# Image network: attention, directional sweeps, patch Fourier convolution and selective scan

A Trainium2 kernel in Tile, and a series of changes to it. Each change is traced through the code, then its result is given.

The printed part centres on `attention`: a convolution phase writes normalised queries to the DRAM tile `qm` and keeps keys and values on chip, and then `tc.If` selects `attend` or `attend_shifted`. `attend` walks 32 query chunks of 512 columns; in each chunk four row groups of TensorE, offset by `LEAD`, build score banks of five passes each, exponentials go into the four `x` tiles that earlier held the image, and `sums` multiplies a finished group by `v` one group later. `attend_shifted` does the same work with a row maximum subtracted, and `Shift.steps` finds the maximum for the next chunk while the present one runs. `moving` loads each chunk's queries into one of two `mq` tiles. `InOrder` chains the instructions of an engine in code order, and pool slots and tracked reads and writes order the rest.

## The inputs

The reference program's inputs, by name, type and shape:

~~~text
x: float32 [1, 48, 128, 128]
L0_conv_qkv_w: float32 [144, 48]
L0_conv_dw_w: float32 [144, 1, 3, 3]
L0_conv_proj_w: float32 [48, 48]
L0_conv_temperature: float32 [1, 1, 1]
L1_conv_down_w: float32 [48, 48, 5]
L1_conv_down_b: float32 [48]
L1_conv_right_w: float32 [48, 48, 5]
L1_conv_right_b: float32 [48]
L1_conv_left_w: float32 [48, 48, 5]
L1_conv_left_b: float32 [48]
L2_conv_w_hidden: float32 [288, 48, 1, 1]
L2_conv_b_hidden: float32 [288]
L2_conv_w_dw: float32 [288, 1, 3, 3]
L2_conv_b_dw: float32 [288]
L2_conv_gamma: float32 [96]
L2_conv_beta: float32 [96]
L2_conv_w_out: float32 [48, 96, 1, 1]
L2_conv_b_out: float32 [48]
L3_conv_A_log: float32 [192, 192]
L3_conv_D_param: float32 [192]
L3_conv_W_B: float32 [192, 192]
L3_conv_b_B: float32 [192]
L3_conv_W_C: float32 [192, 192]
L3_conv_b_C: float32 [192]
L3_conv_W_dt: float32 [192, 192]
L3_conv_b_dt: float32 [192]
~~~

## The kernel

This version passes the check below. Parts that the changes do not touch are left out, as marked.

~~~python
from contextlib import ExitStack
import numpy as np
import concourse.bass as bass
import concourse.tile as tile
from concourse import mybir
from concourse._compat import with_exitstack
F32 = mybir.dt.float32
F16 = mybir.dt.float16
F32R = mybir.dt.float32r
AF = mybir.ActivationFunctionType
ALU = mybir.AluOpType
AX = mybir.AxisListType
PSUM = bass.MemoryType.PSUM
C = 48
H = W = 128
N = H * W
CH = 512
GAP = 49
SIGMOID_1 = 0.7310585786300049
class InOrder:
    def __init__(self, tc, engine):
        self.tc, self.engine, self.last = tc, engine, None
    def __getattr__(self, name):
        method = getattr(self.engine, name)
        def issue(*args, **kwargs):
            ins = method(*args, **kwargs).ins
            if self.last is not None:
                self.tc.add_manual_dep(
# ... lines 29 to 37 left out
def group_stats(nc, pool, psum, st, gmat, name="gn_ps"):
    M = gmat.shape[1]
    mv = pool.tile([M, 2], F32, name="gn_mv")
    nc.vector.bn_aggr(mv, st)
    pm = psum.tile([M, 1], F32, name=name)
    nc.tensor.matmul(pm, lhsT=gmat, rhs=mv[:, 0:1], start=True, stop=True)
    mean = pool.tile([M, 1], F32, name="gn_mean")
    nc.vector.tensor_copy(mean, pm)
    dev = pool.tile([M, 1], F32, name="gn_dev")
    nc.vector.tensor_sub(dev, mv[:, 0:1], mean)
    var = pool.tile([M, 1], F32, name="gn_var")
    nc.vector.scalar_tensor_tensor(var, dev, dev, mv[:, 1:2], ALU.mult, ALU.add)
    pv = psum.tile([M, 1], F32, name=name)
    nc.tensor.matmul(pv, lhsT=gmat, rhs=var, start=True, stop=True)
    std = pool.tile([M, 1], F32, name="gn_std")
    nc.vector.tensor_scalar_add(std, pv, 1e-5)
    nc.scalar.activation(std, std, AF.Sqrt)
    rstd = pool.tile([M, 1], F32, name="gn_rstd")
    nc.vector.reciprocal(rstd, std)
    return mean, rstd
def normalise(nc, out, in_, stats):
    mean, rstd = stats
    nc.vector.tensor_scalar(out, in_, mean, rstd, ALU.subtract, ALU.mult)
def keep_running(pe, out, lhsT, rhs, n):
    for _ in range(n):
        pe.matmul(out, lhsT=lhsT, rhs=rhs, start=True, stop=True)
def rows(ap, n=W):
    return ap.rearrange("c (r w) -> c r w", w=n)
def packed_weights(nc, pool, name, w, dw, cols):
    w1 = pool.tile([128, 4, cols], F32, name="w1")
    nc.scalar.dma_start(w1.rearrange("c t o -> c (t o)"), w)
    wt = pool.tile([128, 4, cols], F32, name=name)
    nc.scalar.dma_start(wt.rearrange("c t o -> c (t o)"), dw)
    nc.vector.tensor_mul(wt, wt, w1)
    return wt
@with_exitstack
def attention(ctx, tc, x1, mp, const, ins):
    nc = tc.nc
    ident, blk = const["ident"], const["blk"]
    NQ = N // CH
    HALF = N // 2
    PART = 2048
    images = ctx.enter_context(tc.tile_pool(name="l0_x", bufs=1))
    image = []
    for i in range(HALF // PART):
        t = images.tile([128, PART], F32, name=f"x{i}")
        nc.gpsimd.memset(t[32:64], 0.0)
        for half in range(2):
            at = half * HALF + i * PART
            nc.sync.dma_start(t[64 * half : 64 * half + C], ins["x"][:, at : at + PART])
        image.append(t)
    dram = ctx.enter_context(tc.tile_pool(name="l0_q", bufs=1, space=bass.MemoryType.DRAM))
    qm = dram.tile([2 * C, N], F32, name="qm")
    parts_of = qm.rearrange("(i p) t -> p i t", i=2)
    kv = ctx.enter_context(tc.tile_pool(name="l0_kv", bufs=1))
    keys = kv.tile([128, 3, N // 4], F32R, name="keys")
    v = kv.tile([128, N // 128, 64], F32, name="v")
    proj = kv.tile([64, 64], F32, name="proj")
    nc.vector.memset(proj, 0.0)
    nc.scalar.dma_start(proj[0:GAP, 0:C], ins["l0_proj"])
    temp = kv.tile([128, 1], F32, name="temp")
    nc.scalar.dma_start(temp, ins["l0_temp"].to_broadcast([128, 1]))
    sgn = kv.tile([128, 1], F32, name="sgn")
    nc.vector.tensor_scalar(sgn, temp, 0.0, 2.0, ALU.is_ge, ALU.mult)
    nc.vector.tensor_scalar_add(sgn, sgn, -1.0)
    absT = kv.tile([128, 1], F32, name="absT")
    nc.vector.tensor_mul(absT, temp, sgn)
    mq = [kv.tile([128, 4, CH], F32R, name=f"mq{n}") for n in range(2)]
    def moving(c):
        m = mq[c % 2]
        src = parts_of[:, :, c * CH : (c + 1) * CH]
        for r in range(0, 128, 32):
            nc.sync.dma_start(m[r : r + 32, 0:2].bitcast(F32), src[0:32])
            for at in (r, r + 16):
                nc.sync.dma_start(m[at : at + 16, 2:4].bitcast(F32), src[32:C])
        return m
    rp = ctx.enter_context(tc.tile_pool(name="l0_r", bufs=2))
    rnp = ctx.enter_context(tc.tile_pool(name="l0_rn", bufs=1))
    late = [kv.tile([128, CH], F32, name=f"late{n}") for n in range(2)]
    with ExitStack() as a:
        act, pe = InOrder(tc, nc.scalar), InOrder(tc, nc.tensor)
        wp = a.enter_context(tc.tile_pool(name="l0_w", bufs=1))
        sp = a.enter_context(tc.tile_pool(name="l0_a", bufs=2))
        fp = a.enter_context(tc.tile_pool(name="l0_f", bufs=4))
        hlp = a.enter_context(tc.tile_pool(name="l0_hl", bufs=2))
        once = a.enter_context(tc.tile_pool(name="l0_a1", bufs=1))
        ps = a.enter_context(tc.tile_pool(name="l0_aps", bufs=4, space=PSUM))
        ps2 = a.enter_context(tc.tile_pool(name="l0_aps2", bufs=2, space=PSUM))
        ps1 = a.enter_context(tc.tile_pool(name="l0_aps1", bufs=1, space=PSUM))
        R = 16
        NB = H // R
        S = W + 2
        bands = [wp.tile([128, R + 2, S], F32, name=f"band{i}") for i in range(2)]
        rests = [wp.tile([128, R // 8, 4, W], F32, name=f"rest{i}") for i in range(2)]
# ... lines 132 to 136 left out
        wt = wp.tile([128, 4, 192], F32, name="wt")
        nc.vector.tensor_mul(wt, raw[1], raw[0])
        K2 = 64 + C
        def piece(i):
            n, at = divmod(i * CH, PART)
            return image[n][:, at : at + CH]
        def wake(first, end):
            for i in range(first, end):
                idle = ps.tile([128, CH], F32, name="p")
                keep_running(pe, idle, ident[0:K2], piece(i)[0:K2], 1)
# ... lines 147 to 149 left out
        pt = ps1.tile([128, 4, 2, 64], F32, name="pt").rearrange("c t n o -> c t (n o)")
        for t in range(4):
            pe.transpose(pt[0:64, t, :], values[:, t, :], ident)
        act.copy(turned, pt[0:64])
        wake(6, 8)
        pt = ps1.tile([128, 4, 2, 64], F32, name="pt")
        for t in range(4):
            pe.matmul(pt[:, t, 0, :], lhsT=turned[:, t, :], rhs=proj, start=True, stop=True)
        act.copy(values, pt[:, :, 0, :])
        wake(8, 11)
        halves = wp.tile([K2, NQ // 2, 6], F32, name="halves")
# ... lines 161 to 166 left out
        def band(b):
            t, e = bands[b % 2], rests[b % 2]
            first = b * R - 1
            two = t[32:C, 2:, :].rearrange("c (k n i) w -> c n k i w", n=2, i=4)
            for p0, p1 in [(0, 10), (10, R + 2)] if b == 0 else [(0, R + 2)]:
                for half in range(2):
                    for i, x in enumerate(image):
                        at = half * H // 2 + i * PART // W
                        lo = max(first + p0, at)
                        hi = min(first + p1, at + PART // W)
                        if lo < hi:
                            normalise(
                                nc,
                                t[0:C, lo - first : hi - first, 1 : W + 1],
                                rows(x[64 * half : 64 * half + C, (lo - at) * W : (hi - at) * W]),
                                stats,
                            )
                if b == 0 and p0 == 0:
                    idle = ps.tile([128, CH], F32, name="p")
# ... lines 186 to 191 left out
                for n in range(2):
# ... lines 193 to 195 left out
                    )
                queue = nc.scalar if b == 0 and p0 == 0 else nc.sync
                for i in range(to.start // 8, to.stop // 8):
                    for n in range(2):
# ... lines 200 to 203 left out
        def conv(p, pv, te, y):
            t, e = te
            both = slice(0, 128)
            for n in range(2):
                for dx in range(3):
                    pe.matmul(
                        rows(p[n]),
                        lhsT=wt[:, dx, both],
                        rhs=t[:, y + 4 * n : y + 4 * n + 4, dx : dx + W],
                        start=(dx == 0),
# ... lines 214 to 224 left out
            for n in range(2):
                rest(p[n], n, both)
            half = [pv[64 * n : 64 * n + 64] for n in range(2)]
            for dx in range(3):
# ... lines 229 to 238 left out
        def take(t0, p, pv):
            sqs, psss, nrms = [], [], []
            for n in range(2):
                sqs.append(sp.tile([128, CH], F32, name="sq"))
                act.activation(sqs[n], p[n], AF.Square)
            vt = once.tile([128, CH], F32, name="vt")
            act.copy(vt, pv)
            for n in range(2):
                psss.append(ps2.tile([128, CH], F32, name="pss"))
                pe.matmul(psss[n], lhsT=blk, rhs=sqs[n], start=True, stop=True)
                nrms.append(rp.tile([128, CH], F32, name="nrm"))
                act.activation(nrms[n], psss[n], AF.Sqrt)
            if t0 == N - 2 * CH:
                for n in range(2):
                    act.copy(late[n], p[n])
                p = late
            pt = ps1.tile([128, 4, 2, 64], F32, name="pt")
            for i in range(4):
                pe.transpose(
                    pt[:, i].rearrange("t n c -> t (n c)"), vt[:, i * 128 : (i + 1) * 128], ident
                )
            tv = slice(t0 // 128, t0 // 128 + 8)
            own = {}
            def scale(get):
                for n in range(2):
                    rn = rnp.tile([128, CH], F32, name="rn")
                    nc.vector.reciprocal(rn, nrms[n])
                    own[n] = get("f", n)
                    nc.vector.scalar_tensor_tensor(own[n], rn, 1e12, p[n], ALU.min, ALU.mult)
            def split(act, get):
                r, at = divmod(t0, N // 4)
                r *= 32
                for n in range(2):
                    f, hl = own[n], get("hl", n)
                    to = slice(t0 + n * CH, t0 + (n + 1) * CH)
                    kc = slice(at + n * CH, at + (n + 1) * CH)
                    act.copy(hl[:, 0].bitcast(F32R), f)
                    nc.gpsimd.tensor_sub(hl[:, 1].bitcast(F32R), f, hl[:, 0])
                    nc.sync.dma_start(parts_of[:, :, to], hl[0:C])
                    nc.sync.dma_start(keys[r : r + 32, 0:2, kc].bitcast(F32), hl[64:96])
                    for i in range(2):
                        nc.sync.dma_start(
                            keys[r + 16 * i : r + 16 * i + 16, 2, kc].bitcast(F32),
                            hl[96 : 64 + C, i],
                        )
            def get(name, n):
                if name == "hl":
                    return hlp.tile([128, 2, CH], F32, name=name)
                return fp.tile([128, CH], F32, name=name)
            if p is not late:
                scale(get)
            nc.vector.tensor_copy(v[:, tv, :].rearrange("t (n i) c -> t i n c", n=2), pt)
            nc.gpsimd.memset(v[:, tv, C:64], 1.0)
            return scale, split, get
        cur = band(0)
        last = first = None
        for b in range(NB):
            if b == NB // 2:
                first = moving(0)
            nxt = band(b + 1) if b + 1 < NB else None
            for y in range(0, R, 8):
                p = [ps.tile([128, CH], F32, name="p") for _ in range(2)]
                pv = ps1.tile([128, CH], F32, name="pv")
                t0 = (b * R + y) * W
                conv(p, pv, cur, y)
                more = take(t0, p, pv)
                if last:
                    last[1](act, last[2])
# ... lines 307 to 310 left out
    with tc.If(small <= bits) as near:
        attend(tc, keys, v, images, moving, first, x1, temp, const, ins, last[0:2])
    with near.Else():
        attend_shifted(tc, keys, v, moving, first, x1, absT, sgn, const, ins, last[0:2])
    nc.scalar.activation(absT, absT, AF.Sqrt)
def adder(nc, pool, ident):
    add = pool.tile([128, 64 + C], F32, name="add")
# ... lines 318 to 325 left out
def attend(ctx, tc, keys, v, images, moving, m, x1, temp, const, ins, last):
    nc = tc.nc
    act, pe, dve = (InOrder(tc, e) for e in (nc.scalar, nc.tensor, nc.vector))
    ident, st = const["ident"], const["st"]
    NQ = N // CH
    R = 4
    KT = N // 128 // R
    PASSES = ((0, 0), (0, 1), (1, 0), (2, 2), (2, 3))
    NP = len(PASSES)
    LEAD = (0, 0, 1, 3)
    G = 8
    ROUNDS = G * NP // R
    SHARED = 3
    OWN = 288
    sp = ctx.enter_context(tc.tile_pool(name="l0_b", bufs=1))
    ep2 = ctx.enter_context(tc.tile_pool(name="l0_add", bufs=1))
    ps_s = ctx.enter_context(tc.tile_pool(name="l0_ps", bufs=7, space=PSUM))
    ps_a = ctx.enter_context(tc.tile_pool(name="l0_pa", bufs=1, space=PSUM))
    sides = [slice(0, 64), slice(64, 128)]
    queries = {0: m}
    banks = {}
    count = [0]
    x = range(4)
    def four():
        n = count[0] % len(x)
        count[0] += 1
        return images.tile([128, 4, CH], F32, name=f"x{n}")
    def turn(n):
        done = []
        for r, lead in enumerate(LEAD):
            at, i = divmod(n + lead, NP)
            c, j = divmod(at, KT)
            if n + lead < 0 or c == NQ:
                continue
            if i == 0:
                banks[r] = ps_s.tile([128, CH], F32, name="s")
            part, x = PASSES[i]
            rows_ = slice(32 * r, 32 * r + 32)
            pe.matmul(
                banks[r],
                lhsT=keys[rows_, part, j * 128 : (j + 1) * 128],
                rhs=queries[c][rows_, x],
                start=(i == 0),
                stop=(i == NP - 1),
            )
            if i == NP - 1:
                done.append((r * KT + j, banks[r]))
        return done
    def group(c, g, help, then=None):
        es, first = [], None
        def exp(e, s):
            act.activation(e, s, AF.Exp, scale=temp)
        for n in range(ROUNDS):
            for j, s in turn((c * KT * NP) + g * ROUNDS + n):
                if len(es) % 4 == 0:
                    e4 = four()
                    first = first or e4
                e = e4[:, len(es) % 4]
                if help and len(es) < SHARED:
                    dve.tensor_copy(e[:, OWN:], s[:, OWN:])
                    exp(e[:, :OWN], s[:, :OWN])
                else:
                    exp(e, s)
                es.append((j, e))
                if then and len(es) == SHARED:
                    then()
        if help:
            late = first[:, 0:SHARED, OWN:]
            exp(late, late)
        return es
    def sums(acc, es, first, end):
        for n in range(0, len(es), 2):
            for (j, e), to in zip(es[n : n + 2], sides):
                pe.matmul(
                    acc[to],
                    lhsT=v[:, j, :],
                    rhs=e,
                    start=(first and n == 0),
                    stop=(end and n == len(es) - 2),
                )
    def spare(name):
        return sp.tile([128, CH], F32, name=name)
    class Finish:
        def __init__(self, c, acc):
# ... lines 410 to 412 left out
            nc.sync.dma_start(self.xres, ins["x"][:, self.cols])
            self.both = spare("both")
            self.acc = acc
        def take(self):
            dve.tensor_copy(self.both, self.acc)
        def divide(self):
            second = spare("second")[0:64]
            dve.tensor_copy(second, self.both[64:128])
            self.y = spare("y")[0:64]
            dve.tensor_add(self.y, self.both[0:64], second)
            rec = spare("rec")[0:64]
            dve.reciprocal(rec[32:64], self.y[32:64])
            self.rec = spare("recs")[0:C]
            for i in range(0, C, 64 - C):
                nc.sync.dma_start(self.rec[i : i + 64 - C], rec[C:64])
        def result(self):
            y = self.y[0:C]
            dve.tensor_mul(y, y, self.rec)
            dve.tensor_add(y, y, self.xres)
            dve.bn_stats(st[:, self.c, :], y)
            nc.sync.dma_start(x1[:, self.cols], y)
    def end():
        cols = slice(N - CH, N)
        xres = spare("xres")[0:C]
        nc.sync.dma_start(xres, ins["x"][:, cols])
        o = spare("both")
        act.copy(o, acc)
        p = ps_s.tile([128, CH], F32, name="s")[0 : 64 + C]
        pe.matmul(p, lhsT=add, rhs=o, start=True, stop=True)
        rec = spare("rec")[0:C]
        dve.reciprocal(rec, p[64 : 64 + C])
        dve.tensor_mul(rec, p[0:C], rec)
        dve.tensor_add(const["end"], rec, xres)
        dve.bn_stats(st[:, NQ - 1, :], const["end"])
    names = {("f", 0): "xres", ("f", 1): "both"}
    own = {key: spare(name) for key, name in names.items()}
    parts = sp.tile([128, 2, 2, CH], F32, name="parts")
    def get(name, n):
        return parts[:, n] if name == "hl" else own[name, n]
    scale, split = last
    scale(get)
    add = adder(nc, ep2, ident)
    behind, finish, acc = [], None, None
    NG = KT * NP // ROUNDS
    for n in range(-max(LEAD), 0):
        turn(n)
    for c in range(NQ):
        for g in range(NG):
            if g == NG - 1 and c + 1 < NQ:
                queries[c + 1] = ahead
                queries.pop(c - 1, None)
            es = group(c, g, c > 0 or g > 1, finish.take if c and g == 1 else None)
            if c and g == 1:
                finish.divide()
            if c and g == 3:
                finish.result()
            if g == 0 and c + 1 < NQ:
                ahead = moving(c + 1)
            if c == 0 and g == 3:
                split(act, get)
            if behind:
                if g == 1:
                    acc = ps_a.tile([128, CH], F32, name="acc")
                sums(acc, behind, g == 1, g == 0)
            if c and g == 0:
                finish = Finish(c - 1, acc)
            behind = es
    sums(acc, behind, False, True)
    end()
@with_exitstack
def attend_shifted(ctx, tc, keys, v, moving, m, x1, absT, sgn, const, ins, last):
    nc = tc.nc
    ident, st = const["ident"], const["st"]
    NQ = N // CH
    HALF = N // 2
    R = range(0, 128, 32)
    KC = N // 4 // CH
    KT = HALF // 128
    TOP = 2
    ep = ctx.enter_context(tc.tile_pool(name="l0_e", bufs=2 * TOP))
    sp = ctx.enter_context(tc.tile_pool(name="l0_b", bufs=1))
    ps_s = ctx.enter_context(tc.tile_pool(name="l0_ps", bufs=TOP, space=PSUM))
    ps_1 = ctx.enter_context(tc.tile_pool(name="l0_p1", bufs=1, space=PSUM))
    k16p = ctx.enter_context(tc.tile_pool(name="l0_k16", bufs=1))
    ps_m = ctx.enter_context(tc.tile_pool(name="l0_pm", bufs=2, space=PSUM))
    np_ = ctx.enter_context(tc.tile_pool(name="l0_nr", bufs=2))
    own = [ep.tile([128, 2, CH], F32, name="e") for _ in range(3)]
    def get(name, n):
        return own[1 + n] if name == "hl" else own[0][:, n]
    scale, split = last
    scale(get)
    split(nc.scalar, get)
    k16 = k16p.tile([128, 2, N // 4], F16, name="k16")
    for n in range(2):
        nc.vector.tensor_copy(k16[:, n], keys[:, 2 * n].bitcast(F32))
    ones = sp.tile([128, 128], F32, name="ones")
    nc.vector.memset(ones, 1.0)
    add = adder(nc, sp, ident)
    class Shift:
        def __init__(self, m):
            self.m = m
            nc.vector.tensor_scalar_mul(m, m.bitcast(F32), sgn)
            self.q16 = sp.tile([128, 2, CH], F16, name="q16")
            for n in range(2):
                nc.vector.tensor_copy(self.q16[:, n], m[:, 2 * n].bitcast(F32))
            self.mx = sp.tile([128, 4, 4 * KC], F32, name="mx")
            self.todo = [(t, i) for t in range(4) for i in range(KC)]
        def steps(self, n):
            for t, i in self.todo[:n]:
                for r in R:
                    pm = ps_m.tile([128, CH], F32, name="pm")
                    for part in range(2):
                        at = slice(r, r + 32 - 16 * part)
                        nc.tensor.matmul(
                            pm,
                            lhsT=self.q16[at, part, t * 128 : (t + 1) * 128],
                            rhs=k16[at, part, i * CH : (i + 1) * CH],
                            start=(part == 0),
                            stop=(part == 1),
                        )
                    to = i * len(R) + r // 32
                    nc.vector.tensor_reduce(self.mx[:, t, to : to + 1], pm, AX.X, ALU.max)
            self.todo = self.todo[n:]
        def largest(self):
            self.nm = sp.tile([128, 4], F32, name="nm")
            nc.vector.tensor_reduce(self.nm, self.mx, AX.X, ALU.max, negate=True)
        def spread(self):
            pb = ps_1.tile([128, CH], F32, name="pmisc")
# ... lines 541 to 548 left out
            self.nr = np_.tile([128, CH], F32, name="nr")
            for r in R:
                nc.scalar.copy(self.nr[r : r + 1], pb[r : r + 1, :])
            return self.m, self.nr
    class Finish:
        def __init__(self, c, acc):
            self.c = c
            self.cols = slice(c * CH, (c + 1) * CH)
            self.xres = sp.tile([C, CH], F32, name="xres")
            nc.sync.dma_start(self.xres, ins["x"][:, self.cols])
            self.o = sp.tile([128, CH], F32, name="o")
            nc.scalar.copy(self.o, acc)
        def result(self):
            p = ps_1.tile([128, CH], F32, name="pmisc")
            nc.tensor.matmul(p[0 : 64 + C], lhsT=add, rhs=self.o, start=True, stop=True)
            rec = sp.tile([C, CH], F32, name="rec")
            nc.vector.reciprocal(rec, p[64 : 64 + C])
            nc.vector.tensor_mul(rec, p[0:C], rec)
            to = rec if self.c < NQ - 1 else const["end"]
            nc.vector.tensor_add(to, rec, self.xres)
            nc.vector.bn_stats(st[:, self.c, :], to)
            if self.c < NQ - 1:
                nc.sync.dma_start(x1[:, self.cols], to)
    def scores(m, nr, j):
        s = ps_s.tile([128, 2, CH], F32, name="s")
# ... lines 574 to 591 left out
        e = ep.tile([128, 2, CH], F32, name="e")
        nc.scalar.activation(e, s, AF.Exp, scale=absT)
        return e
    def sums(acc, j, e):
        for half in range(2):
            nc.tensor.matmul(
                acc[64 * half : 64 * half + 64],
                lhsT=v[:, half * KT + j, :],
                rhs=e[:, half, :],
                start=(j == 0),
                stop=(j == KT - 1),
            )
# ... lines 604 to 608 left out
    ahead = shift.spread()
    behind = finish = shift = None
    for c in range(NQ):
        m, nr = ahead
        if c + 1 < NQ:
            shift = Shift(moving(c + 1))
        for n, run in enumerate(runs):
            es = [scores(m, nr, j) for j in run]
            if shift is not None:
                if shift.todo:
                    shift.steps(len(run) + (1 if n % 4 == 3 else 0))
                    if not shift.todo:
                        shift.largest()
                elif n == len(runs) - 2:
                    ahead = shift.spread()
                    shift = None
            if behind is not None:
                for args in behind:
                    sums(*args)
                if n == 0:
                    finish = Finish(c - 1, behind[0][0])
                elif n == 2 and finish is not None:
                    finish.result()
                    finish = None
            if n == 0:
                acc = ps_1.tile([128, CH], F32, name="acc")
            behind = [(acc, j, e) for j, e in zip(run, es)]
    for args in behind:
        sums(*args)
    Finish(NQ - 1, acc).result()
@with_exitstack
def sweeps(ctx, tc, xq, other, x1, stage, const, ins):
    nc = tc.nc
    pool = ctx.enter_context(tc.tile_pool(name="l1", bufs=1))
    ps1 = ctx.enter_context(tc.tile_pool(name="l1_ps1", bufs=1, space=PSUM))
    ps = ctx.enter_context(tc.tile_pool(name="l1_ps", bufs=1, space=PSUM))
    K = 64 + C
    E = 3
    S = W + 2 * E
    L = W + 1
# ... lines 649 to 664 left out
    def load(r):
        staged[r] = stage.tile([128, 2, CH], F32, name="m").rearrange("c a b -> c (a b)")[0:C]
        size = min(8 * W, end.start - r * W)
        nc.sync.dma_start(staged[r][:, 0:size], x1[:, r * W : r * W + size])
# ... lines 669 to 672 left out
    idle = ps1.tile([128, CH], F32, name="idle")
# ... lines 674 to 677 left out
    off = pool.tile([C, 1], F32, name="off")
    nc.vector.scalar_tensor_tensor(off, mean, -1.0, rstd, ALU.mult, ALU.mult)
    sums_of = [[ps.tile([128, CH], F32, name=f"p{m}{k}") for k in range(2)] for m in range(2)]
# ... lines 681 to 700 left out
    def row(h):
        return t[:, E + h, :]
    def col(x):
        return u[:, x, :]
    steps = []
    for h in range(1, H):
        steps.append((0, row(h), row(h), row(h - 1)))
    for h in range(H - 2, -1, -1):
        steps.append((0, row(h), row((h - 1) % H), row(h + 1)))
# ... lines 710 to 713 left out
    down, up, right = H - 1, 2 * (H - 1), 3 * (H - 1)
    def parts(first, count, streams, length):
        for k in range(count):
            at, size = k % length, min(length, count - k // length * length)
            cuts = [L * m // streams + size - 1 - 2 * at for m in range(1, streams)]
            yield first + k, list(zip([0, *cuts], [*cuts, L]))
    def turn(h):
        for at, y in ((0, E + h), (64, E + h - 1)):
            act.copy(
                u[at : at + C, :, y : y + 2].rearrange("c w y -> c y w"),
                t[0:C, E + h : E + h + 2, E : E + W],
            )
# ... lines 726 to 730 left out
    def stretch():
        _, xr = todo.pop(0)
        dve.bn_stats(const["st2"][:, len(done), :], xr)
        done.append(xr)
# ... lines 735 to 771 left out
def patch_conv(ctx, tc, xq, other, x3, stage, const, ins):
# ... lines 773 to 776 left out
    G = 4
    wp = ctx.enter_context(tc.tile_pool(name="l2_w", bufs=1))
    vp = ctx.enter_context(tc.tile_pool(name="l2_v", bufs=4))
    sp = ctx.enter_context(tc.tile_pool(name="l2_s", bufs=2))
    ps_c = ctx.enter_context(tc.tile_pool(name="l2_pc", bufs=4, space=PSUM))
    ps_f = ctx.enter_context(tc.tile_pool(name="l2_pf", bufs=1, space=PSUM))
    ps_o = ctx.enter_context(tc.tile_pool(name="l2_po", bufs=2, space=PSUM))
    wt = packed_weights(nc, wp, "wt", ins["l2_w"], ins["l2_dw"], C6)
    bdw = wp.tile([128, C6], F32, name="bdw")
    nc.sync.dma_start(bdw, ins["l2_bdw"])
    nc.vector.tensor_add(wt[:, 1, :], wt[:, 1, :], bdw)
    fm = wp.tile([128, 2, 64], F32, name="fm")
    nc.sync.dma_start(fm.rearrange("p f n -> p (f n)"), ins["c_fm"])
    gm = wp.tile([128, 64], F32, name="gm")
    nc.sync.dma_start(gm, ins["c_gm"])
    gamma = wp.tile([128, C2], F32, name="gamma")
    nc.scalar.dma_start(gamma, ins["l2_gamma"].to_broadcast([128, C2]))
    beta = wp.tile([128, C2], F32, name="beta")
    nc.scalar.dma_start(beta, ins["l2_beta"].to_broadcast([128, C2]))
    wout = wp.tile([C2, C], F32, name="wout")
    nc.sync.dma_start(wout, ins["l2_wout"])
    bout = wp.tile([C, 1], F32, name="bout")
    nc.sync.dma_start(bout, ins["l2_bout"])
    def over_rows(ap):
        return ap.unsqueeze(1).to_broadcast([128, G, C2])
    def over_channels(ap):
        return ap.unsqueeze(2).to_broadcast([128, G, C2])
    K1 = C + 1
    SP = W + 2
    RN = 8
    M = 64 - K1
    KR = 3 * (K1 - 2 * M)
# ... lines 809 to 813 left out
    idle = ps_c.tile([128, C6], F32, name="pc")
# ... lines 815 to 817 left out
    rests = [wp.tile([128, RN // 2, W], F32, name=f"rest{i}") for i in range(3)]
    const["x3"] = [
        stage.tile([128, 2, CH], F32, name="m").rearrange("c a b -> c (a b)")[0:C2]
        for _ in range(2)
    ]
    def rest(y):
        return rests[(y + 1) // RN % 3][:, (y + 1) % RN // 2, :]
    def fill(r, first=0, end=RN, queue=nc.sync):
        at = slice(1 + r + first, 1 + r + end)
        inside = xp[0:64, at, 1 : W + 1]
# ... lines 828 to 847 left out
    def columns(g):
        pcs[g] = [ps_c.tile([128, C6], F32, name="pc") for _ in range(G)]
# ... lines 850 to 858 left out
    def outside(g, i):
        return g * G + i + 1 == H
    def others(g):
        qkv[g] = vp.tile([128, G, C6], F32, name="qkv")
# ... lines 863 to 874 left out
    def dft(g, at, forms):
        p = ps_f.tile([128, 2, CH], F32, name="f")
# ... lines 877 to 889 left out
    def keys(g):
        p = dft(g, C2, (0, 1))
        prod[g] = sp.tile([128, 2, G * C2], F32, name="k")
        act.copy(prod[g], p)
    def queries(g):
        p = dft(g, 0, (0, 0))
        dve.tensor_mul(prod[g], p, prod[g])
    def back(g):
        po = ps_o.tile([128, G, C2], F32, name="po")
# ... lines 899 to 907 left out
        mu = sp.tile([128, G], F32, name="mu")
        dve.tensor_reduce(mu, po, AX.X, ALU.add)
        dve.tensor_scalar_mul(mu, mu, 1.0 / C2)
        y = sp.tile([128, G, C2], F32, name="y")
        dve.tensor_sub(y, po, over_channels(mu))
        sq = sp.tile([128, G, C2], F32, name="sq")
        act.activation(sq, y, AF.Square)
        lns[g] = y, sq
    def gate(g):
        y, sq = lns.pop(g)
        var = sp.tile([128, G], F32, name="var")
# ... lines 919 to 927 left out
    def turn(g):
        y = ys.pop(g)
        pt = ps_o.tile([C2, G, 128], F32, name="po")
        for r in range(G):
            pe.transpose(pt[:, r, :], y[:, r, :], ident)
        yts[g] = sp.tile([C2, G, 128], F32, name="yt")
        act.copy(yts[g], pt)
    def leave(g):
        pw = ps_o.tile([64 + C, 2, W], F32, name="po")
# ... lines 937 to 941 left out
        for n in range(2):
            xc = rows(xq[0:C, g * CH + 2 * n * W : g * CH + (2 * n + 2) * W])
            dve.scalar_tensor_tensor(xc, pw[64 * n : 64 * n + C], bout, xc, ALU.add, ALU.add)
    def count(g):
        dve.bn_stats(const["st"][:, g, :], xq[0:C, g * CH : (g + 1) * CH])
        if g % 4 == 3:
# ... lines 948 to 953 left out
    NG = H // G
# ... lines 955 to 978 left out
def token_stats(tc, pool, psum, const):
    nc = tc.nc
    mean, rstd = group_stats(nc, pool, psum, const["st"], const["gmat"])
    so = pool.tile([C, 2], F32, name="so")
    nc.vector.tensor_copy(so[:, 0:1], rstd)
    nc.vector.scalar_tensor_tensor(so[:, 1:2], mean, -1.0, rstd, ALU.mult, ALU.mult)
    p = psum.tile([2 * C, 2], F32, name="gn_so")
# ... lines 986 to 988 left out
def scan(ctx, tc, x3, const, ins, out):
# ... lines 990 to 994 left out
    D = 4 * C
    L = CH
    NP = 2
    LC = NP * L
    NR = 16
    T = N // 4
    NCK = T // LC
    Q = D // 2
    P = 3
    NG = Q // P
    BK = 16
    NB = L // BK // 4
    wp = ctx.enter_context(tc.tile_pool(name="l3_w", bufs=1))
    ap = ctx.enter_context(tc.tile_pool(name="l3_a", bufs=2))
    sp = ctx.enter_context(tc.tile_pool(name="l3_s", bufs=1))
    hp = ctx.enter_context(tc.tile_pool(name="l3_h", bufs=2))
    bp = ctx.enter_context(tc.tile_pool(name="l3_b", bufs=3))
    ep = ctx.enter_context(tc.tile_pool(name="l3_e", bufs=2))
    dram = ctx.enter_context(tc.tile_pool(name="l3_y", bufs=1, space=bass.MemoryType.DRAM))
    dram2 = ctx.enter_context(tc.tile_pool(name="l3_dd", bufs=2, space=bass.MemoryType.DRAM))
    ps_a = ctx.enter_context(tc.tile_pool(name="l3_pa", bufs=2, space=PSUM))
    ps_y = ctx.enter_context(tc.tile_pool(name="l3_py", bufs=2, space=PSUM))
    ps_z = ctx.enter_context(tc.tile_pool(name="l3_pz", bufs=1, space=PSUM))
    ps_p = ctx.enter_context(tc.tile_pool(name="l3_pp", bufs=1, space=PSUM))
    def load(name, shape, eng):
        t = wp.tile(shape, F32, name=name)
        eng.dma_start(t, ins[f"l3_{name}"])
        return t
# ... lines 1023 to 1032 left out
    minus = wp.tile([C2, C2], F32, name="minus")
    sig = wp.tile([128, 128], F32, name="sig")
    def tables():
        act.activation(a, a, AF.Exp)
        nc.vector.tensor_scalar_mul(a, a, -1.0)
        act.mul(minus, plus, -1.0)
        act.mul(sig, ident, SIGMOID_1)
    cw = wp.tile([128, 3, LC // BK, 2 * BK], F32, name="cw")
    pool.memset(cw, 0.0)
    carry = wp.tile([128, Q, 3], F32, name="carry")
    yd = dram.tile([D, T], F32, name="yd")
    yu = dram.tile([D, T], F32, name="yu")
    yu_by = yu.rearrange("(c a b) l -> a c b l", a=2, b=2)
    def rows2(t):
        return t.rearrange("c (i j) -> c i j", j=64)
    def prepare(ci):
        bt = ap.tile([128, 3, LC], F32, name="bt")
        rep = dram2.tile([D, 2, LC], F32, name="rep")
        rep_by = rep.rearrange("(c a b) s l -> a c b s l", a=2, b=2)
        ct = sp.tile([128, 3, LC], F32, name="ct")
        us = []
        steps = []
        def first():
            t = hp.tile([128, P, 3, LC], F32, name="h")[0:C2].rearrange("c p k l -> c (p k l)")
# ... lines 1057 to 1060 left out
            for part in range(NP):
                us.append(ap.tile([C2, 2, L], F32, name="xn"))
# ... lines 1063 to 1066 left out
            def both(lhsT, m):
                t = ps_a.tile([128, LC], F32, name="dA")
# ... lines 1069 to 1078 left out
            def split(b, z):
                bias = bdt[:, b : b + 1]
                act.activation(e[:, b], z, AF.Abs, bias=bias)
                nc.vector.tensor_scalar(dd[:, b, 1], z, bias, 0.0, ALU.add, ALU.max)
            def take_both(out, t, bias):
                act.activation(out, t, AF.Identity, bias=bias)
# ... lines 1085 to 1119 left out
        def accumulator():
            return ps_p.tile([128, L], F32, name="pp")
        def part_steps(part):
# ... lines 1123 to 1126 left out
            x = ap.tile([C2, 2, L], F32, name="xn")
# ... lines 1128 to 1157 left out
            def split(b):
                def f():
                    z = r["z", b][0:C2]
                    bias = bdt[:, b : b + 1]
                    act.activation(e[:, b, :], z, AF.Abs, bias=bias)
                    act.activation(dd[:, b, 1, :], z, AF.Relu, bias=bias)
                return f
            def exp(b):
                def f():
                    act.activation(e[:, b, :], e[:, b, :], AF.Exp, scale=-1.0)
                    act.activation(w[:, b, :], e[:, b, :], AF.Copy, bias=1.0)
                return f
            def log():
                act.activation(ln, w, AF.Ln)
            def back():
                act.activation(w, w, AF.Copy, bias=-1.0)
            def total(b):
# ... lines 1175 to 1181 left out
                return f
            def take(b):
                return lambda: act.copy(dd[:, b, 0, :], r["z", b][0:C2])
            def with_u():
                pool.tensor_mul(dd[:, :, 1, :], dd[:, :, 0, :], x)
            def direct():
                for b in range(2):
                    act.activation(
                        e[:, b, :], x[:, b, :], AF.Copy, scale=dp[:, b : b + 1]
                    )
            def store():
                for i in range(2):
                    half = slice(i * C, (i + 1) * C)
                    for b in range(2):
                        nc.sync.dma_start(rep_by[i][:, b, :, cols], dd[half, b])
                    nc.sync.dma_start(yu_by[i][:, :, at * L : (at + 1) * L], e[half])
            def take_b(k):
                return lambda: act.activation(
                    bt[:, k, cols], r["b", k], AF.Identity, bias=bb[:, k : k + 1]
                )
            def z(b):
                return project(lambda i: wdt[:, i, b, :], C2, ("z", b))
            def b_(k):
                return project(lambda i: wb[:, i, k, :], 128, ("b", k))
# ... lines 1206 to 1230 left out
        def place_c(h, k):
            half = slice(h * 64, (h + 1) * 64)
            return lambda: act.copy(
                cw[half, k, :, h * BK : (h + 1) * BK],
                ct[half, k].rearrange("n (m t) -> n m t", t=BK),
            )
# ... lines 1237 to 1240 left out
        else:
            dd0 = sp.tile([C2, 2, 2, L], F32, name="dd")
# ... lines 1243 to 1256 left out
        def take_c(part, k):
            return lambda: act.activation(
                ct[:, k, part * L : (part + 1) * L], held["c"], AF.Identity, bias=bc[:, k : k + 1]
            )
# ... lines 1261 to 1267 left out
    def contract(h, g, ci):
        ys = ep.tile([8, P, NP * NB, BK], F32, name="ys")
        ev = ep.tile([128, NP, NB * P * BK], F32, name="ev")
        y, z = {}, {}
        HB = BK // 2
        n = NP * NB * P
        def products(part):
            def f():
                y[part] = ps_y.tile([128, NB * P * BK], F32, name="y")
# ... lines 1277 to 1290 left out
        def hand_on():
            act.copy(carry[:, g * P : (g + 1) * P, :].unsqueeze(3), h[:, :, :, LC - 1 : LC])
        def take(part):
            return lambda: act.copy(ev[:, part], y[part])
        def pick():
            z[0] = ps_z.tile([32 + 8, HB * n], F32, name="yz")
# ... lines 1297 to 1306 left out
        def leave(half):
            return lambda: act.copy(
                ys[:, :, :, half * HB : (half + 1) * HB].rearrange("m p q t -> m q p t"),
                z[0][32 * half : 32 * half + 8].rearrange("m (t q p) -> m q p t", t=HB, p=P),
            )
        def store():
            to = yd[g * 2 * P : (g + 1) * 2 * P, ci * LC : (ci + 1) * LC]
            to = to.rearrange("(p f) (j t) -> f j p t", f=2, j=4)
            for f in range(2):
                act.dma_start(to[f], ys[4 * f : 4 * f + 4].rearrange("m p q t -> m p (q t)"))
# ... lines 1317 to 1328 left out
    def windows(t):
        return t.rearrange("d l -> (d l)").rearrange("(n t e) -> n t e", t=128, e=D)
    ends = []
    def finish(g):
        px = slice(g * CH, (g + 1) * CH)
        def read_u():
            yy, xo = ends[g % 4]
            nc.sync.dma_start(xo, x3[:, px])
            nc.sync.dma_start(yy[:, 1], windows(yu)[g])
        def read_d():
            nc.sync.dma_start(ends[g % 4][0][:, 0], windows(yd)[g])
        pt = {}
        def add():
            yy, xo = ends[g % 4]
            pt[0] = ps_p.tile([64 + C, 2, 2, 64], F32, name="pp")
# ... lines 1344 to 1362 left out
        def by_column(t):
            return t.rearrange("c (r j b) -> c b r j", j=64, b=2)
        def take_out(b):
            return lambda: act.copy(
                by_column(ends[g % 4][1])[:, b],
                pt[0][64 * b : 64 * b + C].rearrange("c i a j -> c (i a) j"),
            )
        def write():
            nc.sync.dma_start(out[:, px], ends[g % 4][1])
# ... lines 1372 to 1381 left out
    for ci in range(NCK):
# ... lines 1383 to 1385 left out
        for g in range(NG):
            h = hp.tile([128, P, 3, LC], F32, name="h")
            for slot in range(3 * P):
# ... lines 1389 to 1392 left out
                if (g, slot) == (1, 1):
                    while place:
                        place.pop(0)()
                    if ci + 1 == NCK:
                        ct = sp.tile([128, 3, LC], F32, name="ct").rearrange("c k l -> c (k l)")
                        dd = sp.tile([C2, 2, 2, L], F32, name="dd").rearrange(
# ... lines 1399 to 1410 left out
                if k == 0:
                    dt, du = (bp.tile([128, LC], F32, name=n) for n in ("dt", "du"))
# ... lines 1413 to 1424 left out
                dA = ps_a.tile([128, LC], F32, name="dA")
# ... lines 1426 to 1446 left out
def tile_kernel(ctx: ExitStack, tc: tile.TileContext, ins: dict, out: bass.AP):
    nc = tc.nc
    cp = ctx.enter_context(tc.tile_pool(name="const", bufs=1))
    dram = ctx.enter_context(tc.tile_pool(name="x3", bufs=1, space=bass.MemoryType.DRAM))
    const = constants_on_chip(tc, cp, ins)
    x1 = dram.tile([C, N], F32, name="x1")
    x3 = dram.tile([C, N], F32, name="x3")
    stage = ctx.enter_context(tc.tile_pool(name="stage", bufs=2))
    with ExitStack() as image:
        last = image.enter_context(tc.tile_pool(name="last", bufs=1))
        const["end"] = last.tile([C, CH], F32, name="end")
        attention(tc, x1, stage, const, ins)
        xp = image.enter_context(tc.tile_pool(name="image", bufs=1))
        const["l1_w"] = xp.tile([128, 3, 3, 64 + C], F32, name="l1_w")
        xa = xp.tile([128, W * (W + 6)], F32, name="xa")
        xb = xp.tile([128, (H + 6) * (W + 6)], F32, name="xb")
# ... lines 1463 to 1466 left out
def constants_on_chip(tc, cp, ins):
# ... lines 1468 to 1476 left out
    for name, shape in shapes:
        const[name] = cp.tile(shape, F32, name=name)
        nc.scalar.dma_start(const[name], ins[f"c_{name}"])
    const["so"] = cp.tile([2 * C, 2], F32, name="so")
    const["st"] = cp.tile([C, N // CH, 6], F32, name="st")
    const["st2"] = cp.tile([C, 2 * N // CH, 6], F32, name="st2")
    return const
@with_exitstack
def scan_stats(ctx, tc, const):
    pool = ctx.enter_context(tc.tile_pool(name="io", bufs=1))
    psum = ctx.enter_context(tc.tile_pool(name="io_ps", bufs=1, space=PSUM))
    token_stats(tc, pool, psum, const)
# ... lines 1489 to 1528 left out
def layout(i):
    def gapped(a):
        o = np.zeros((a.shape[0], 64), a.dtype)
        o[:, 0:32] = a[:, 0:32]
        o[:, 33:49] = a[:, 32:48]
        return o
    def turned(a):
        return np.concatenate([a[:, 16:], a[:, :16], a[:, :16]], 1)
    def qkvs(a):
        q, k, v = (a[:, n * C : (n + 1) * C] for n in range(3))
        return np.concatenate([turned(q), turned(k), gapped(v)], 1)
    a = {k: np.asarray(v) for k, v in i.items()}
    o = {"x": a["x"].reshape(C, N)}
    def both(a, at=(0, 64)):
        o = np.zeros((128, a.shape[1]), a.dtype)
        for b in at:
            o[b : b + a.shape[0]] = a
        return o
# ... lines 1547 to 1568 left out
    K = 64 + C
# ... lines 1570 to 1588 left out
    D = 4 * C
    al = a["L3_conv_A_log"].reshape(D // 2, 2, 3, 64)
    o["l3_a"] = al.transpose(1, 3, 2, 0).reshape(128, 3, D // 2)
    def by_row(v):
        v = v.reshape(C, 2, 2, *v.shape[1:])
        return v.transpose(1, 0, 2, *range(3, v.ndim)).reshape(2 * C, 2, *v.shape[3:])
    def twice(v):
        v = v.reshape(*v.shape[:-1], 3, 1, 64)
        return np.concatenate([v, v], -2).reshape(*v.shape[:-3], 3, 128)
# ... lines 1598 to 1606 left out
def kernel(**inputs):
# ... lines 1608 to 1611 left out
    for name, a in {**layout(inputs), **constants()}.items():
        arrays[f"in_{name}_dram"] = a
        ins[name] = nc.dram_tensor(
            f"in_{name}_dram", a.shape, mybir.dt.from_np(a.dtype), kind="ExternalInput"
        ).ap()
    out = nc.dram_tensor("out_0_dram", (C, N), F32, kind="ExternalOutput").ap()
# ... lines 1618 to 1622 left out
~~~

## The check

Each version is built for the chip and then run in the instruction-level simulator with its race detector on. The run must end, and the outputs must be finite and agree with the reference within bounds. A version can fail by a data race (a PSUM bank conflict among them), a semaphore race, a deadlock, NaN or inf, wrong values, a read of memory that it has not written, or a refusal by the build. The simulator fills memory that was never written with NaN and refuses most reads of bytes that still belong to an earlier tile. Tile gives a tile its slot at its first write; tiles of one tag take their slots in the order in which the code first writes them, while other ready work may be reordered; a deadlock over slots is found when the kernel is built.

## Change 1, to the kernel above

~~~diff
--- before.py
+++ after.py
@@ -102,9 +102,9 @@
     nc.vector.tensor_scalar_add(sgn, sgn, -1.0)
     absT = kv.tile([128, 1], F32, name="absT")
     nc.vector.tensor_mul(absT, temp, sgn)
-    mq = [kv.tile([128, 4, CH], F32R, name=f"mq{n}") for n in range(2)]
+    mp = ctx.enter_context(tc.tile_pool(name="l0_m", bufs=2))
     def moving(c):
-        m = mq[c % 2]
+        m = mp.tile([128, 4, CH], F32R, name="mq")
         src = parts_of[:, :, c * CH : (c + 1) * CH]
         for r in range(0, 128, 32):
             nc.sync.dma_start(m[r : r + 32, 0:2].bitcast(F32), src[0:32])
@@ -332,11 +332,11 @@
     KT = N // 128 // R
     PASSES = ((0, 0), (0, 1), (1, 0), (2, 2), (2, 3))
     NP = len(PASSES)
-    LEAD = (0, 0, 1, 3)
-    G = 8
+    LEAD = (0, 1, 2, 4)
+    G = 16
     ROUNDS = G * NP // R
-    SHARED = 3
-    OWN = 288
+    HELP = 12
+    ep = ctx.enter_context(tc.tile_pool(name="l0_e", bufs=G // 4))
     sp = ctx.enter_context(tc.tile_pool(name="l0_b", bufs=1))
     ep2 = ctx.enter_context(tc.tile_pool(name="l0_add", bufs=1))
     ps_s = ctx.enter_context(tc.tile_pool(name="l0_ps", bufs=7, space=PSUM))
@@ -345,11 +345,12 @@
     queries = {0: m}
     banks = {}
     count = [0]
-    x = range(4)
     def four():
-        n = count[0] % len(x)
+        n = count[0] % 8
         count[0] += 1
-        return images.tile([128, 4, CH], F32, name=f"x{n}")
+        if n < 4:
+            return images.tile([128, 4, CH], F32, name=f"x{n}")
+        return ep.tile([128, 4, CH], F32, name="e")
     def turn(n):
         done = []
         for r, lead in enumerate(LEAD):
@@ -371,27 +372,23 @@
             if i == NP - 1:
                 done.append((r * KT + j, banks[r]))
         return done
-    def group(c, g, help, then=None):
-        es, first = [], None
+    def group(c, g, help):
+        waiting, es = [], []
         def exp(e, s):
             act.activation(e, s, AF.Exp, scale=temp)
         for n in range(ROUNDS):
             for j, s in turn((c * KT * NP) + g * ROUNDS + n):
                 if len(es) % 4 == 0:
                     e4 = four()
-                    first = first or e4
                 e = e4[:, len(es) % 4]
-                if help and len(es) < SHARED:
-                    dve.tensor_copy(e[:, OWN:], s[:, OWN:])
-                    exp(e[:, :OWN], s[:, :OWN])
+                if help and len(es) < HELP and len(es) % 2:
+                    dve.tensor_copy(e, s)
+                    waiting.append(e)
                 else:
                     exp(e, s)
                 es.append((j, e))
-                if then and len(es) == SHARED:
-                    then()
-        if help:
-            late = first[:, 0:SHARED, OWN:]
-            exp(late, late)
+        for e in waiting:
+            exp(e, e)
         return es
     def sums(acc, es, first, end):
         for n in range(0, len(es), 2):
@@ -412,9 +409,7 @@
             self.xres = spare("xres")[0:C]
             nc.sync.dma_start(self.xres, ins["x"][:, self.cols])
             self.both = spare("both")
-            self.acc = acc
-        def take(self):
-            dve.tensor_copy(self.both, self.acc)
+            act.copy(self.both, acc)
         def divide(self):
             second = spare("second")[0:64]
             dve.tensor_copy(second, self.both[64:128])
@@ -461,14 +456,14 @@
             if g == NG - 1 and c + 1 < NQ:
                 queries[c + 1] = ahead
                 queries.pop(c - 1, None)
-            es = group(c, g, c > 0 or g > 1, finish.take if c and g == 1 else None)
+            es = group(c, g, c > 0 or g > 0)
             if c and g == 1:
                 finish.divide()
-            if c and g == 3:
+            if c and g == 2:
                 finish.result()
             if g == 0 and c + 1 < NQ:
                 ahead = moving(c + 1)
-            if c == 0 and g == 3:
+            if c == 0 and g == 1:
                 split(act, get)
             if behind:
                 if g == 1:
@@ -521,14 +516,14 @@
             for t, i in self.todo[:n]:
                 for r in R:
                     pm = ps_m.tile([128, CH], F32, name="pm")
-                    for part in range(2):
-                        at = slice(r, r + 32 - 16 * part)
+                    for n in range(2):
+                        at = slice(r, r + 32 - 16 * n)
                         nc.tensor.matmul(
                             pm,
-                            lhsT=self.q16[at, part, t * 128 : (t + 1) * 128],
-                            rhs=k16[at, part, i * CH : (i + 1) * CH],
-                            start=(part == 0),
-                            stop=(part == 1),
+                            lhsT=self.q16[at, n, t * 128 : (t + 1) * 128],
+                            rhs=k16[at, n, i * CH : (i + 1) * CH],
+                            start=(n == 0),
+                            stop=(n == 1),
                         )
                     to = i * len(R) + r // 32
                     nc.vector.tensor_reduce(self.mx[:, t, to : to + 1], pm, AX.X, ALU.max)
~~~

The change takes the `mq` tiles from a two-slot pool, doubles `G`, alternates `x` and `e` tiles in `four()`, reworks the `dve` help and `Finish`, and renames the loop variable in `steps`. Two things are to be checked: whether `self.todo[n:]` in `steps` still drops every pair just processed, and whether each `mq` slot has had its last read when `moving` writes the next tile.

`steps` takes the slice `self.todo[:n]` once, and then `for n in range(2)` rebinds the parameter. `n` is therefore 1 at `self.todo = self.todo[n:]`, and one pair is dropped however many were processed. That may spoil the values of `attend_shifted`, which only a run of that branch can meet; slots are settled earlier, when the kernel is built.

`first` holds one `mq` slot before `tc.If`. Both branches receive it, and `attend_shifted` calls `moving` only for `c + 1`, so its chunk 0 also needs `first`. The release waits for the `Else` block, and `attend` has one slot left, which `moving(1)` takes.

At `c` 1, `g` 0, `moving(2)` needs a slot. A chunk has `KT * NP` = 160 rounds. In round 316 row group 3, with lead 4, reaches 320 and reads `queries[2]`; in round 317 row groups 0 to 2 still read `queries[1]`. `pe` keeps that order. The tile of `moving(1)` is freed only behind a matmul that needs `moving(2)`, which waits for that slot. The circle is closed.

Verdict: it deadlocks.

Result: the version deadlocked.

~~~text
DeadlockException: Deadlock detected!
Tile mq_2657 (needed by I-2658, InstDMACopy from kernel.py::110) is waiting for a slot of tag 'mq' (without tag= or offset=, a tile's tag is its name) of pool 'l0_m' (bufs=2); all of that tag's slots are held by mq_1543, mq_814.
Tile xres_4958 (needed by I-4959, InstDMACopy from kernel.py::410) is waiting for a slot of tag 'xres' (without tag= or offset=, a tile's tag is its name) of pool 'l0_b' (bufs=1); all of that tag's slots are held by xres_3822.
If the tiles on a line above must be live at the same time, raise bufs= for their tag or give some of them another tag.
  line 1613, in kernel: with tile.TileContext(nc) as tc:
~~~

## Change 2, to the kernel above

~~~diff
--- before.py
+++ after.py
@@ -102,9 +102,9 @@
     nc.vector.tensor_scalar_add(sgn, sgn, -1.0)
     absT = kv.tile([128, 1], F32, name="absT")
     nc.vector.tensor_mul(absT, temp, sgn)
-    mq = [kv.tile([128, 4, CH], F32R, name=f"mq{n}") for n in range(2)]
+    mp = ctx.enter_context(tc.tile_pool(name="l0_m", bufs=2))
     def moving(c):
-        m = mq[c % 2]
+        m = mp.tile([128, 4, CH], F32R, name="mq")
         src = parts_of[:, :, c * CH : (c + 1) * CH]
         for r in range(0, 128, 32):
             nc.sync.dma_start(m[r : r + 32, 0:2].bitcast(F32), src[0:32])
~~~

The change replaces the two fixed `mq` tiles with tiles that `moving` takes, one per call, from a new pool `mp` with two slots. Two things are to be checked: whether the slot of `first`, written before `tc.If` and read in both branches, can be released when a branch needs it, and whether all reads of one chunk's `mq` precede the `moving` call that reuses its slot.

`first = moving(0)` is written at `b == NB // 2`, before `tc.If`, and takes one of the two slots of `mp`. `attend` reads it as `queries = {0: m}`. `attend_shifted` receives it as well and calls `moving` only for `c + 1`, so its chunk 0 can come from no other tile. A slot is released after all accesses of its tile, and those in `Else` come after the whole `attend` block. Throughout `attend` one slot is left.

`moving(1)` takes that slot at `c` 0, `g` 0. `moving(2)` is called at `c` 1, `g` 0 and needs the slot back. A chunk has `KT * NP` = 32 × 5 = 160 rounds, so chunk 1 covers rounds 160 to 319 of row group 0.

Row group 3 runs with lead 3. In round 317 it reaches 320 and reads `queries[2]`, while row groups 0 to 2 still read `queries[1]` in round 318. `pe` issues in code order. Those last reads stand behind a matmul that needs `moving(2)`, and `moving(2)` waits for them. Neither can go first, so the build deadlocks.

Verdict: it deadlocks.

Result: the version deadlocked.

~~~text
DeadlockException: Deadlock detected!
Tile mq_2612 (needed by I-2613, InstDMACopy from kernel.py::110) is waiting for a slot of tag 'mq' (without tag= or offset=, a tile's tag is its name) of pool 'l0_m' (bufs=2); all of that tag's slots are held by mq_1478, mq_814.
Tile xres_4937 (needed by I-4938, InstDMACopy from kernel.py::413) is waiting for a slot of tag 'xres' (without tag= or offset=, a tile's tag is its name) of pool 'l0_b' (bufs=1); all of that tag's slots are held by xres_3785.
If the tiles on a line above must be live at the same time, raise bufs= for their tag or give some of them another tag.
  line 1618, in kernel: with tile.TileContext(nc) as tc:
~~~

## Change 3, to the kernel above

~~~diff
--- before.py
+++ after.py
@@ -332,11 +332,11 @@
     KT = N // 128 // R
     PASSES = ((0, 0), (0, 1), (1, 0), (2, 2), (2, 3))
     NP = len(PASSES)
-    LEAD = (0, 0, 1, 3)
-    G = 8
+    LEAD = (0, 1, 2, 4)
+    G = 16
     ROUNDS = G * NP // R
-    SHARED = 3
-    OWN = 288
+    HELP = 12
+    ep = ctx.enter_context(tc.tile_pool(name="l0_e", bufs=G // 4))
     sp = ctx.enter_context(tc.tile_pool(name="l0_b", bufs=1))
     ep2 = ctx.enter_context(tc.tile_pool(name="l0_add", bufs=1))
     ps_s = ctx.enter_context(tc.tile_pool(name="l0_ps", bufs=7, space=PSUM))
@@ -371,27 +371,23 @@
             if i == NP - 1:
                 done.append((r * KT + j, banks[r]))
         return done
-    def group(c, g, help, then=None):
-        es, first = [], None
+    def group(c, g, help):
+        waiting, es = [], []
         def exp(e, s):
             act.activation(e, s, AF.Exp, scale=temp)
         for n in range(ROUNDS):
             for j, s in turn((c * KT * NP) + g * ROUNDS + n):
                 if len(es) % 4 == 0:
                     e4 = four()
-                    first = first or e4
                 e = e4[:, len(es) % 4]
-                if help and len(es) < SHARED:
-                    dve.tensor_copy(e[:, OWN:], s[:, OWN:])
-                    exp(e[:, :OWN], s[:, :OWN])
+                if help and len(es) < HELP and len(es) % 2:
+                    dve.tensor_copy(e, s)
+                    waiting.append(e)
                 else:
                     exp(e, s)
                 es.append((j, e))
-                if then and len(es) == SHARED:
-                    then()
-        if help:
-            late = first[:, 0:SHARED, OWN:]
-            exp(late, late)
+        for e in waiting:
+            exp(e, e)
         return es
     def sums(acc, es, first, end):
         for n in range(0, len(es), 2):
@@ -461,14 +457,14 @@
             if g == NG - 1 and c + 1 < NQ:
                 queries[c + 1] = ahead
                 queries.pop(c - 1, None)
-            es = group(c, g, c > 0 or g > 1, finish.take if c and g == 1 else None)
+            es = group(c, g, c > 0 or g > 0)
             if c and g == 1:
                 finish.divide()
-            if c and g == 3:
+            if c and g == 2:
                 finish.result()
             if g == 0 and c + 1 < NQ:
                 ahead = moving(c + 1)
-            if c == 0 and g == 3:
+            if c == 0 and g == 1:
                 split(act, get)
             if behind:
                 if g == 1:
@@ -521,14 +517,14 @@
             for t, i in self.todo[:n]:
                 for r in R:
                     pm = ps_m.tile([128, CH], F32, name="pm")
-                    for part in range(2):
-                        at = slice(r, r + 32 - 16 * part)
+                    for n in range(2):
+                        at = slice(r, r + 32 - 16 * n)
                         nc.tensor.matmul(
                             pm,
-                            lhsT=self.q16[at, part, t * 128 : (t + 1) * 128],
-                            rhs=k16[at, part, i * CH : (i + 1) * CH],
-                            start=(part == 0),
-                            stop=(part == 1),
+                            lhsT=self.q16[at, n, t * 128 : (t + 1) * 128],
+                            rhs=k16[at, n, i * CH : (i + 1) * CH],
+                            start=(n == 0),
+                            stop=(n == 1),
                         )
                     to = i * len(R) + r // 32
                     nc.vector.tensor_reduce(self.mx[:, t, to : to + 1], pm, AX.X, ALU.max)
~~~

The change doubles `G`, alters `LEAD`, has `dve` copy whole score tiles for later exponentials, drops the `then` callback, and renames the loop variable in `steps`. Two things are to be checked: whether the four `x` slots in `four()` can hold the current group and `behind` together, and whether `self.both` is written before `divide` reads it.

`G` is 16, so a group calls `four()` four times and takes `x0` to `x3`, each tag with one slot. Group 0 fills all four, and `sums` reads them only after `group(0, 1)` has been issued. Group 1 asks for `x0` again at its first exponential.

That exponential waits for `sums` of group 0, and every later score of the group writes an `x` tile in the same position, so no score bank is freed. Group 1 begins at round 20 with three banks open, from rounds 16, 18 and 19. Rounds 20, 21, 23 and 24 open four more, which makes the 7 of `ps_s`. Round 25 needs an eighth, and its matmul stops `pe`. `sums` stands behind it on `pe`, so `x0` is never released and the build deadlocks.

`self.both` was written only by `take`, whose one caller was the dropped `then`. `divide` now reads a tile that nothing wrote. `steps` also leaves `n` at 1 before `self.todo[n:]`. Neither fault decides the result, since the deadlock already ends the build.

Verdict: it deadlocks.

Result: the version deadlocked.

~~~text
DeadlockException: Deadlock detected!
Tile xres_2682 (needed by I-2683, InstDMACopy from kernel.py::409) is waiting for a slot of tag 'xres' (without tag= or offset=, a tile's tag is its name) of pool 'l0_b' (bufs=1); all of that tag's slots are held by xres_1400.
Tile x0_1558 (needed by I-1559, InstActivation from kernel.py::26) is waiting for a slot of tag 'x0' (without tag= or offset=, a tile's tag is its name) of pool 'l0_x' (bufs=1); all of that tag's slots are held by x0_1430.
Tile s_1582 (needed by I-1583, InstMatmult from kernel.py::26) is waiting for a slot of tag 's' (without tag= or offset=, a tile's tag is its name) of pool 'l0_ps' (bufs=7); all of that tag's slots are held by s_1522, s_1531, s_1536, s_1553, s_1563, s_1572, s_1577.
[cut]
~~~

## Change 4, to the kernel above

This one passes the check and is taken as given; later changes start from it.

~~~diff
--- before.py
+++ after.py
@@ -332,11 +332,11 @@
     KT = N // 128 // R
     PASSES = ((0, 0), (0, 1), (1, 0), (2, 2), (2, 3))
     NP = len(PASSES)
-    LEAD = (0, 0, 1, 3)
-    G = 8
+    LEAD = (0, 1, 2, 4)
+    G = 16
     ROUNDS = G * NP // R
-    SHARED = 3
-    OWN = 288
+    HELP = 12
+    ep = ctx.enter_context(tc.tile_pool(name="l0_e", bufs=G // 4))
     sp = ctx.enter_context(tc.tile_pool(name="l0_b", bufs=1))
     ep2 = ctx.enter_context(tc.tile_pool(name="l0_add", bufs=1))
     ps_s = ctx.enter_context(tc.tile_pool(name="l0_ps", bufs=7, space=PSUM))
@@ -345,11 +345,12 @@
     queries = {0: m}
     banks = {}
     count = [0]
-    x = range(4)
     def four():
-        n = count[0] % len(x)
+        n = count[0] % 8
         count[0] += 1
-        return images.tile([128, 4, CH], F32, name=f"x{n}")
+        if n < 4:
+            return images.tile([128, 4, CH], F32, name=f"x{n}")
+        return ep.tile([128, 4, CH], F32, name="e")
     def turn(n):
         done = []
         for r, lead in enumerate(LEAD):
@@ -371,27 +372,23 @@
             if i == NP - 1:
                 done.append((r * KT + j, banks[r]))
         return done
-    def group(c, g, help, then=None):
-        es, first = [], None
+    def group(c, g, help):
+        waiting, es = [], []
         def exp(e, s):
             act.activation(e, s, AF.Exp, scale=temp)
         for n in range(ROUNDS):
             for j, s in turn((c * KT * NP) + g * ROUNDS + n):
                 if len(es) % 4 == 0:
                     e4 = four()
-                    first = first or e4
                 e = e4[:, len(es) % 4]
-                if help and len(es) < SHARED:
-                    dve.tensor_copy(e[:, OWN:], s[:, OWN:])
-                    exp(e[:, :OWN], s[:, :OWN])
+                if help and len(es) < HELP and len(es) % 2:
+                    dve.tensor_copy(e, s)
+                    waiting.append(e)
                 else:
                     exp(e, s)
                 es.append((j, e))
-                if then and len(es) == SHARED:
-                    then()
-        if help:
-            late = first[:, 0:SHARED, OWN:]
-            exp(late, late)
+        for e in waiting:
+            exp(e, e)
         return es
     def sums(acc, es, first, end):
         for n in range(0, len(es), 2):
@@ -412,9 +409,7 @@
             self.xres = spare("xres")[0:C]
             nc.sync.dma_start(self.xres, ins["x"][:, self.cols])
             self.both = spare("both")
-            self.acc = acc
-        def take(self):
-            dve.tensor_copy(self.both, self.acc)
+            act.copy(self.both, acc)
         def divide(self):
             second = spare("second")[0:64]
             dve.tensor_copy(second, self.both[64:128])
@@ -461,14 +456,14 @@
             if g == NG - 1 and c + 1 < NQ:
                 queries[c + 1] = ahead
                 queries.pop(c - 1, None)
-            es = group(c, g, c > 0 or g > 1, finish.take if c and g == 1 else None)
+            es = group(c, g, c > 0 or g > 0)
             if c and g == 1:
                 finish.divide()
-            if c and g == 3:
+            if c and g == 2:
                 finish.result()
             if g == 0 and c + 1 < NQ:
                 ahead = moving(c + 1)
-            if c == 0 and g == 3:
+            if c == 0 and g == 1:
                 split(act, get)
             if behind:
                 if g == 1:
@@ -521,14 +516,14 @@
             for t, i in self.todo[:n]:
                 for r in R:
                     pm = ps_m.tile([128, CH], F32, name="pm")
-                    for part in range(2):
-                        at = slice(r, r + 32 - 16 * part)
+                    for n in range(2):
+                        at = slice(r, r + 32 - 16 * n)
                         nc.tensor.matmul(
                             pm,
-                            lhsT=self.q16[at, part, t * 128 : (t + 1) * 128],
-                            rhs=k16[at, part, i * CH : (i + 1) * CH],
-                            start=(part == 0),
-                            stop=(part == 1),
+                            lhsT=self.q16[at, n, t * 128 : (t + 1) * 128],
+                            rhs=k16[at, n, i * CH : (i + 1) * CH],
+                            start=(n == 0),
+                            stop=(n == 1),
                         )
                     to = i * len(R) + r // 32
                     nc.vector.tensor_reduce(self.mx[:, t, to : to + 1], pm, AX.X, ALU.max)
~~~

## Change 5, on top of change 4

~~~diff
--- before.py
+++ after.py
@@ -516,14 +516,14 @@
             for t, i in self.todo[:n]:
                 for r in R:
                     pm = ps_m.tile([128, CH], F32, name="pm")
-                    for n in range(2):
-                        at = slice(r, r + 32 - 16 * n)
+                    for part in range(2):
+                        at = slice(r, r + 32 - 16 * part)
                         nc.tensor.matmul(
                             pm,
-                            lhsT=self.q16[at, n, t * 128 : (t + 1) * 128],
-                            rhs=k16[at, n, i * CH : (i + 1) * CH],
-                            start=(n == 0),
-                            stop=(n == 1),
+                            lhsT=self.q16[at, part, t * 128 : (t + 1) * 128],
+                            rhs=k16[at, part, i * CH : (i + 1) * CH],
+                            start=(part == 0),
+                            stop=(part == 1),
                         )
                     to = i * len(R) + r // 32
                     nc.vector.tensor_reduce(self.mx[:, t, to : to + 1], pm, AX.X, ALU.max)
~~~

The change renames the inner loop variable of `Shift.steps` from `n` to `part`, in the slice, both operands and the `start` and `stop` flags. Two things are to be checked: whether `self.todo[n:]` drops exactly the pairs that the call processed, and whether `todo` empties early enough for `largest` to run and `spread` to renew `ahead` in every chunk.

`n` is the parameter of `steps`, and after the change no line of its body assigns it. `self.todo[:n]` is processed and `self.todo[n:]` is kept, so the two slices meet exactly. `part` 0 uses 32 partitions with `start`, and `part` 1 uses 16 with `stop`. As the Trainium skill states in "PSUM — Partial Sum Buffer", the first clears the written-bits and the second adds. Column `i * len(R) + r // 32` covers 0 to 31, the width of `mx`.

`todo` begins with 4 × `KC` = 32 pairs. `sums` starts at `j == 0` and stops at `KT - 1` = 63, so a chunk's runs carry 64 key tiles, and each call takes at least `len(run)` pairs. The list is empty by the run that holds the 32nd tile, and `largest` follows the call that empties it.

`ep` has 2 × `TOP` = 4 slots for `es` and `behind` together, which points to runs of at most two tiles, so the 30 or more tiles left span many more than two runs. `n == len(runs) - 2` thus finds `todo` empty, and `spread` renews `ahead` before the next chunk reads it. `attend` does not use `Shift`, and `steps` is again line for line that of the first kernel, which passes the check.

Verdict: it passes the check.

Result: the version passed the check.

## Change 6, on top of change 4

~~~diff
--- before.py
+++ after.py
@@ -102,9 +102,9 @@
     nc.vector.tensor_scalar_add(sgn, sgn, -1.0)
     absT = kv.tile([128, 1], F32, name="absT")
     nc.vector.tensor_mul(absT, temp, sgn)
-    mq = [kv.tile([128, 4, CH], F32R, name=f"mq{n}") for n in range(2)]
+    mp = ctx.enter_context(tc.tile_pool(name="l0_m", bufs=2))
     def moving(c):
-        m = mq[c % 2]
+        m = mp.tile([128, 4, CH], F32R, name="mq")
         src = parts_of[:, :, c * CH : (c + 1) * CH]
         for r in range(0, 128, 32):
             nc.sync.dma_start(m[r : r + 32, 0:2].bitcast(F32), src[0:32])
@@ -345,12 +345,11 @@
     queries = {0: m}
     banks = {}
     count = [0]
+    x = range(4)
     def four():
-        n = count[0] % 8
+        n = count[0] % len(x)
         count[0] += 1
-        if n < 4:
-            return images.tile([128, 4, CH], F32, name=f"x{n}")
-        return ep.tile([128, 4, CH], F32, name="e")
+        return images.tile([128, 4, CH], F32, name=f"x{n}")
     def turn(n):
         done = []
         for r, lead in enumerate(LEAD):
~~~

The change takes the `mq` tiles from a two-slot pool and makes `four()` cycle through only the four `x` tiles, leaving `G` at 16. Two things are to be checked: whether the `x` slots can hold the current group while `behind` still awaits `sums`, and whether `steps` empties `todo` in time for `ahead` to leave an `mq` slot before `moving` needs it.

`four()` now returns `x0` to `x3` in turn, one slot each, and a group of `G` = 16 scores takes all four. `es = group(...)` is issued before `sums(acc, behind, ...)`. The first exponential of group 1 therefore waits for the `x0` of group 0, whose readers are those `sums`.

No score of group 1 can leave its bank meanwhile. Three banks are open from rounds 16, 18 and 19, and rounds 20, 21, 23 and 24 open four more, which fills the 7 slots of `ps_s`. The matmul of round 25 needs an eighth and blocks `pe`, and `sums` is chained behind it. `x0`, the bank and `sums` wait on one another.

`steps` leaves `n` at 1, so `todo` loses one of its 32 pairs per call, but the `mq` slots already fail in `attend`. `first` is needed by both branches and keeps its slot. `moving(2)` then needs the slot of `moving(1)`, whose reads in round 317 follow the read of `queries[2]` in round 316. That second circle lies in chunk 1; `pe` stops in chunk 0.

Verdict: it deadlocks.

Result: the version deadlocked.

~~~text
DeadlockException: Deadlock detected!
Tile mq_2657 (needed by I-2658, InstDMACopy from kernel.py::110) is waiting for a slot of tag 'mq' (without tag= or offset=, a tile's tag is its name) of pool 'l0_m' (bufs=2); all of that tag's slots are held by mq_1543, mq_814.
Tile xres_2686 (needed by I-2687, InstDMACopy from kernel.py::409) is waiting for a slot of tag 'xres' (without tag= or offset=, a tile's tag is its name) of pool 'l0_b' (bufs=1); all of that tag's slots are held by xres_1402.
Tile x0_1561 (needed by I-1562, InstActivation from kernel.py::26) is waiting for a slot of tag 'x0' (without tag= or offset=, a tile's tag is its name) of pool 'l0_x' (bufs=1); all of that tag's slots are held by x0_1432.
[cut]
~~~
